# A change to a kernel

A Trainium2 kernel in raw Bass. Each change is traced through the code before it is run; then its result is given, and at the end why.

## The inputs

From the reference program:

~~~python
kernel_name = 'mk_pixart_resid_d2_seqx_r4_0a0f34'
~~~

The reference program's inputs, by name, type and shape:

~~~text
x: float32 [8, 256, 256]
ctx_1024: float32 [8, 120, 256]
condB_tau: float32 [8]
fside_BxS2_0: float32 [8, 120]
L0_xcond_Wq: float32 [256, 256]
L0_xcond_bq: float32 [256]
L0_xcond_Wk: float32 [256, 256]
L0_xcond_bk: float32 [256]
L0_xcond_Wv: float32 [256, 256]
L0_xcond_bv: float32 [256]
L0_xcond_Wo: float32 [256, 256]
L0_xcond_bo: float32 [256]
L0_ffn_ln1_g: float32 [256]
L0_ffn_ln1_b: float32 [256]
L0_ffn_ln2_g: float32 [256]
L0_ffn_ln2_b: float32 [256]
L0_ffn_wq: float32 [256, 256]
L0_ffn_bq: float32 [256]
L0_ffn_wk: float32 [256, 256]
L0_ffn_bk: float32 [256]
L0_ffn_wv: float32 [256, 256]
L0_ffn_bv: float32 [256]
L0_ffn_wo: float32 [256, 256]
L0_ffn_bo: float32 [256]
L0_ffn_gate_w: float32 [256, 8]
L0_ffn_gate_b: float32 [8]
L0_ffn_w1: float32 [8, 256, 1024]
L0_ffn_b1: float32 [8, 1024]
L0_ffn_w2: float32 [8, 1024, 256]
L0_ffn_b2: float32 [8, 256]
L1_xcond_Wq: float32 [256, 256]
L1_xcond_bq: float32 [256]
L1_xcond_Wk: float32 [256, 256]
L1_xcond_bk: float32 [256]
L1_xcond_Wv: float32 [256, 256]
L1_xcond_bv: float32 [256]
L1_xcond_Wo: float32 [256, 256]
L1_xcond_bo: float32 [256]
L1_ffn_Wc: float32 [256, 32, 4]
L1_ffn_bc: float32 [32, 4]
L1_ffn_W1: float32 [32, 4, 256, 32]
L1_ffn_b1: float32 [32, 4, 32]
L1_ffn_W2: float32 [32, 4, 256, 32]
L1_ffn_b2: float32 [32, 4, 256]
~~~

## The kernel

This version passes the check below. Parts that the changes do not touch are left out, as marked.

~~~python
from contextlib import ExitStack
import concourse.bass as bass
from concourse import mybir
from concourse.alu_op_type import AluOpType as ALU
F32 = mybir.dt.float32
BF = mybir.dt.bfloat16
I32 = mybir.dt.int32
U32 = mybir.dt.uint32
# ... lines 9 to 14 stand in the diff
NTILE = 23
EPS = 1e-5
QP = (0, 0, 0, 1, 1, 2)
KP = (0, 1, 2, 0, 1, 0)
T_KEYS = ((-3.01, -2.92, -2.8), (), (-3.03, -2.92, -2.8))
T_CROSS = (-3.7, -3.4, -2.95, -2.75, -2.5, -2.25)
# ... lines 21 to 23 left out
T_PROJECT = ((1.44, 1.82, 2.56), (1.28, 1.49, 1.66), (1.4, 1.65, 2.03))
T_AFTER = (2.1, 2.35, 2.67, 2.85, 3.35, 3.45)
T_FRONT = (2.1, 2.35, 2.6, 2.85, 3.1, 3.35)
# ... lines 27 to 33 stand in the diff
C_DESC, C_K128, C_J, C_TIE, C_TRI, C_BASE, C_E, C_P, C_TOK = 0, 8, 24, 47, 79, 143, 151, 159, 160
def layer(n):
    return n // NB
def cross(n):
    return layer(n) != 1
def units(n):
    return 4 if cross(n) else 8
def place(n, u):
# ... lines 42 to 47 stand in the diff
    tasks = []
    def task(times, *segments):
        tasks.append([times, list(segments), 0])
    for n in range(first, first + count):
        m, L = n - first, layer(n)
        e = EARLY[m] if m < 3 else m
        def at(times):
            return [(e if times[0] < -2 else m) + t for t in times]
        if cross(n):
            task(at(T_KEYS[L]), [("kp", n)], [("ks", n), ("vp", n)], [("kr", n), ("kd", n)])
            task(at(T_CROSS), [("na", n, 0)], [("nb", n, 0)], [("zt", n)], [("qp", n)], [("qs", n)], [("qd", n), ("of", n)])
        else:
            task(at(T_SELF), [("na", n, 0)], [("nb", n, 0), ("na", n, 1)], [("nb", n, 1)], [("zt", n)], [("qp", n)],
                 [("qs", n), ("kp", n)], [("qd", n), ("ks", n)], [("kr", n), ("kd", n), ("vp", n), ("of", n)])
        per = 4 if cross(n) else 8
        segments = []
        for qt in range(2):
            for u in range(per):
                segments.append(([("mh", n, 0)] if qt and u == 0 else []) + [("mx", n, qt * per + u)])
        segments += [[("mh", n, 1)], [("mt", n)]]
        task(at(even(2 * per + 3, *T_MAX[L])), *segments)
        task(at(T_PROJECT[L]), [("p0", n)], [("p1", n)], [("p2", n)])
        if L == 1:
            task(at(T_AFTER), [("na", n, 2), ("xy", n)], [("nb", n, 2), ("hs", n)], [("gt", n)], [("gl", n)], [("gr", n)],
                 [("gs", n)])
        if L == 2:
            task(at(T_FRONT), [("na", n, 3)], [("nb", n, 3)], [("ft", n)], [("fw", n)], [("fm", n)], [("fp", n)])
    for times, segments in others:
        task(times, *segments)
    tasks.sort(key=lambda t: t[0][0])
    out = []
    def sides(now):
        for t in tasks:
            times, segments, done = t
            while done < len(segments) and now >= times[min(done, len(times) - 1)]:
# ... lines 83 to 86 left out
        sides(k / 10)
    for n in range(first, first + count):
        m, U = n - first, units(n)
# ... lines 90 to 96 stand in the diff
    for k in range(48):
        sides(count + k / 8)
    for t in tasks:
# ... lines 100 to 102 left out
def order():
    out = [("in", 0), ("a0",), ("tb", 0)]
    out += pipeline(0, 16, [
        (T_LOADS, [[("ld", i)] for i in range(6)]),
        ((NB + 2.5,), [[("w3",)]]),
        (T_WEIGHTS, [[("ew", k)] for k in range(9)])])
    out += [("cnt",), ("fe", 0), ("fe", 1), ("fe", 2), ("ro", 0), ("fi", 0), ("ro", 1), ("own",)]
    for j in range(NTILE):
        if j + 2 < NTILE:
            out.append(("ro", j + 2))
        out.append(("be", j))
        if j + 1 < NTILE:
            out.append(("fi", j + 1))
        out.append(("se", j))
    out += [("a2",), ("tb", 2), ("wc",)]
    others = [([(EARLY[b] if b < 3 else b) + t for t in T_BEFORE], [[("bg", b)], [("ba", b)]]) for b in range(NB)]
    others.append(([NB + 0.05], [[("wt",)]]))
    for b in range(NB):
        t = max(NB + T_GATHER[0] + T_GATHER[1] * b, b + T_FRONT[-1] + 0.1)
        others.append(([t, t + T_GATHER[1] / 2], [[("gp", b, 0), ("gc", b, 0, 0), ("gc", b, 0, 1)],
# ... lines 123 to 125 left out
    for b in range(4):
        if b + 1 < 4:
            out.append(("e1", b + 1))
        out += [("e2", b, q) for q in range(8)]
    out.append(("tu", 0))
    for m in range(32):
        if m + 1 < 32:
            out.append(("tu", m + 1))
        out.append(("cm", m))
    return out
STEPS = order()
def ordinals():
    no = {}
    for what, *key in STEPS:
# ... lines 140 to 143 left out
def count(what, *key):
    return NO[what][key]
class Ring:
    def __init__(self, size, users):
        self.of, self.free = {}, {}
        users = list(users)
        for k, (step, left) in enumerate(users):
            self.of[step] = k % size
            self.free[step] = users[k - size][1] if k >= size else None
def bank_users():
    for what, *key in STEPS:
        s = (what, *key)
        if what in ("zt", "mx", "mt", "p1", "p2", "gt", "vp"):
            yield s, ({"zt": "z_turned", "mx": "max_done", "mt": "max_turned", "p1": "o_scaled", "p2": "resid",
                       "gt": "g_turned", "vp": "v_done"}[what], NO[what][tuple(key)])
        elif what in ("qp", "kp"):
            yield s, ("split_f", SPLIT[s] + 1)
        elif what == "gl":
            yield s, ("gate", 7 * (key[0] - 8) + 1)
        elif what == "gr":
            yield s, ("rank", 5 * (key[0] - 8) + 2)
        elif what == "ft":
            yield s, ("f_turned", 2 * (key[0] - 16) + 1)
        elif what == "fw":
            yield s, ("perm0", key[0] - 15)
        elif what == "fp":
            yield s, ("perm_turned", key[0] - 15)
        elif what == "cnt":
            yield s, ("rows_of", 1)
        elif what == "ro":
            yield s, ("zt_done", NO["ro"][tuple(key)])
        elif what == "be":
            yield (*s, 0), ("mid_a", key[0] + 1)
            yield (*s, 1), ("mid_b", key[0] + 1)
        elif what == "e1":
            yield s, ("up", key[0] + 1)
        elif what == "e2":
            yield s, ("down", 8 * key[0] + key[1] + 1)
        elif what == "tu":
            yield s, ("turned_b" if key[0] % 2 else "turned_a", key[0] // 2 + 1)
SPLIT = {s: k for k, s in enumerate(s for s in STEPS if s[0] in ("qp", "kp"))}
UNIT = {s[1:]: k for k, s in enumerate(s for s in STEPS if s[0] == "sc")}
BANKS = Ring(3, bank_users())
def score_users():
    for what, *key in STEPS:
        s = (what, *key)
        if what == "sc":
            yield s, (("exp", UNIT[tuple(key)] + 1),)
        elif what == "fi":
            yield s, (("up_a", key[0] + 1), ("up_b", key[0] + 1))
        elif what == "gp":
            yield s, (("sorted_a" if key[1] == 0 else "sorted_b", 2 * key[0] + 2),)
        elif what == "cm" and key[0] % 2 == 0:
            yield s, (("added", key[0] // 2 + 1),)
PAIRS = Ring(2, score_users())
NORM = {s[1:]: k for k, s in enumerate(s for s in STEPS if s[0] == "na")}
HT = Ring(2, [(s, ("logits", s[1] - 7) if s[0] == "gt" else ("choice", s[1] - 15)) for s in STEPS if s[0] in ("gt", "ft")])
class Gate:
    def __init__(self, engine, sems):
        self.engine, self.sems, self.passed = engine, sems, {}
    def wait_ge(self, name, value):
        if self.passed.get(name, 0) < value:
            self.engine.wait_ge(self.sems[name], value)
            self.passed[name] = value
    def free(self, signal):
# ... lines 209 to 214 stand in the diff
def build(nc, D, out, stack):
    hb = nc.dram_tensor("hb", (2048, 256), F32, kind="Internal").ap()
    ib = nc.dram_tensor("ib", (8 * CAP, 1), F32, kind="Internal").ap()
    yb = nc.dram_tensor("yb", (NTILE * 128, 256), F32, kind="Internal").ap()
    ones, lo_ap = D["ones"].bitcast(BF), D["lo"].bitcast(BF)
    xv = D["x"].rearrange("(t p) d -> p t d", p=128)
# ... lines 221 to 226 left out
    def size(shape, dt):
        n = 2 if dt == BF else 4
# ... lines 229 to 231 left out
    class Area:
        def __init__(self, start, end=nc.sbuf_usable_end):
            self.p, self.end = start, end
        def new(self, name, shape, dt=F32):
            t = at(name, shape, dt, self.p)
            self.p += size(shape, dt)
            assert self.p <= self.end, (name, self.p, self.end)
            return t
        def ring(self, name, count, shape, dt=F32):
            return [self.new(f"{name}{i}", shape, dt) for i in range(count)]
# ... lines 242 to 248 left out
    idb = g0.new("idb", [128, 128], BF)
    vec = g0.new("vec", [128, 160])
    cst = g0.new("cst", [128, 176])
    lo = g0.new("lo", [128, 2, 128], BF)
    mhalf = vec[:, 136:138]
    st = g0.ring("st", 3, [128, 2, 6])
    mvs = g0.ring("mv", 3, [128, 8])
# ... lines 256 to 259 left out
    hT = g0.ring("ghT", 2, [128, 2, 256])
    pos = g0.new("pos", [128, NT], I32)
    posf = g0.new("posf", [128, NT])
    ohb = g0.ring("ohb", 2, [128, 3, 8], BF)
    mx = g0.new("mx", [128, 2])
    rk = g0.new("rk", [128, 2, 8])
    carry = g0.ring("carry", 2, [128, 8])
    Wb = g0.ring("W_", 2, [128, 2560])
# ... lines 268 to 273 left out
    class Attention:
        def __init__(self, tag, ksw):
            s, m = Area(s_at, r_at), Area(r_at, r_end)
            self.ctx = Area(r_end - 8192, r_end).new(f"ctx{tag}", [128, 2, NB * CK])
            self.tb = s.new(f"tb{tag}", [128, 2, 8])
            self.dsx = s.new(f"dsx{tag}", [3, NB, CK], BF)
            self.Ub = s.ring(f"Ub{tag}_", 2, [128, 2, 2, 256])
            both = [(s.new(f"O{tag}_{i}", [128, 2, 256]), s.new(f"L{tag}_{i}", [64, 64])) for i in range(2)]
            self.O, self.Lr = [b[0] for b in both], [b[1] for b in both]
            self.nm = s.ring(f"nm{tag}_", 2, [128, 16])
            self.Mh = s.ring(f"Mh{tag}_", 4, [128, 32], BF)
            self.mT = s.ring(f"mT{tag}_", 2, [32, 256], BF)
            self.sel = s.new(f"sel{tag}", [64, 2, 4, 128])
            self.z = m.ring(f"z{tag}_", 2, [128, 2, 256])
            self.zT = m.ring(f"zT{tag}_", 2, [128, 2, 256])
# ... lines 289 to 300 stand in the diff
    AA, AB = Attention("a", 256), Attention("b", CK)
    def att(n):
        return AA if n < 16 else AB
# ... lines 304 to 310 left out
    w1 = Area(r_at).new("mw1", [128, 8, 2, 1024])
    w2 = Area(r_at + 65536).new("mw2", [128, 8, 8, 256])
# ... lines 313 to 331 left out
    zt = ma.ring("zt", 3, [128, 256])
    mzT = ma.ring("mzT", 2, [128, 2, 128])
    mid = ma.new("mid", [128, 1024])
    mdT = ma.new("mdT", [128, 8, 128])
    yt = ma.ring("yt", 3, [128, 256])
# ... lines 337 to 344 left out
    z2 = fz.new("z2", [128, NT, 256], BF)
    pT = fz.new("pT", [128, NT, 128], BF)
    Yz = fz.ring("Yz", 2, [128, 2, 256])
    z01 = at("z01", [128, NT, 2, 256], BF, y_at)
    BD = [at(f"BD{i}", [128, 8, 4, 64], F32, y_at + 8192 * i) for i in range(2)]
    c2 = ta.new("c2", [128, 2, 128])
    Tmp = ta.ring("etmp", 2, [128, 8, 64])
    Yn = ta.ring("Yn", 2, [128, 2, 256])
    names = ("idb va delta tb na nb split_m v_done max_done mh recip o_scaled resid gate rank cnt rows_of own up_b mid_b "
             "ysum back fz perm sorted_b up down turned_b added "
             "z_turned split_f max_turned exp u_copied g_turned zt_done up_a mid_a f_turned perm0 perm_turned sorted_a "
             "relu turned_a mhalf ohb0 rs split_r split_l offset xy y0 fr fl bd0 "
             "z_t proj v_t mx mt sc pv p1 p2 gt logits gr table ztr up_mm mid_t down_mm ft choice pt gp e1 e2 turn comb "
             "d_vec d_idf d_W0 d_W1 d_W2 d_gw d_cst d_lo d_zero d_h d_s d_w1 d_w2 d_i d_b2 d_wc d_v1 d_c2 d_out").split()
    names += [f"d_x{i}" for i in range(8)] + [f"d_g{i}" for i in range(8)] + [f"d_v2{b}" for b in range(3)]
    names += [f"d_{w}{i}" for w in "qkrm" for i in range(4)] + [f"d_{w}{i}" for w in "zy" for i in range(3)]
    names += ["d_o0", "d_o1"] + [f"d_{w}_{t}" for w in ("delta", "ctx", "ones", "dsx", "sel") for t in "ab"]
    sems = {name: stack.enter_context(nc.semaphore(f"s_{name}")) for name in names}
# ... lines 363 to 366 left out
    def pair(*step):
        return PS[PAIRS.of[step]]
# ... lines 369 to 373 left out
        return bass.IndirectOffsetOnAxis(ap=pos[:, n:n + 1].bitcast(U32), axis=0)
    def z_of(n):
# ... lines 376 to 387 stand in the diff
    def norm_io(n, i):
        b = n % NB
# ... lines 390 to 395 left out
        if (i == 0 and cross(n)) or i == 1:
            z = att(n).z[z_of(n) % 2]
            dst = [z[:, k, :] for k in range(2)]
        elif i == 3:
            dst = [Yz[b % 2][:, k, :] for k in range(2)]
        else:
            dst = ys
        return (xs if i in (0, 3) else ys), dst, ready
    def normed(n):
        return "nb", NB_AT[n, 0 if cross(n) else 1]
    def tensor(e):
        g = Gate(e, sems)
        def z_turn(n):
            z, b = att(n).z[z_of(n) % 2], bank("zt", n)
# ... lines 410 to 415 left out
            i.then_inc(sems["z_t"], 1)
        def project_in(what, n):
            A, W, b = att(n), LW[layer(n)], bank(what, n)
            w = W.q if what == "qp" else W.k
            if what == "kp" and cross(n):
                rhs, cols = A.ctx[:, :, CK * (n % NB):CK * (n % NB) + CK], CK
                g.wait_ge(f"d_ctx_{tag(n)}", 16)
            else:
                rhs, cols = A.zT[z_of(n) % 2], 256
                g.wait_ge("z_turned", z_of(n) + 1)
            g.wait_ge(f"d_W{layer(n)}", 16)
            g.free(BANKS.free[what, n])
            for half in range(2):
                for k in range(2):
                    i = e.matmul(b[:, 256 * half:256 * half + cols], w[:, k, 128 * half:128 * half + 128], rhs[:, k, :],
                                 start=k == 0, stop=k == 1)
            i.then_inc(sems["proj"], 1)
        def values_in(n):
            A, W, b = att(n), LW[layer(n)], bank("vp", n)
            if cross(n):
                lhs, m = [A.ctx[:, :, CK * (n % NB):CK * (n % NB) + CK]], CK
                g.wait_ge(f"d_ctx_{tag(n)}", 16)
            else:
                zT = A.zT[z_of(n) % 2]
                lhs, m = [zT[:, :, 0:128], zT[:, :, 128:256]], 128
            g.wait_ge(f"d_W{layer(n)}", 16)
            g.free(BANKS.free["vp", n])
            for kt in range(len(lhs)):
                for k in range(2):
                    i = e.matmul(b[0:m, 256 * kt:256 * kt + 256], lhs[kt][:, k, :], W.v[:, k, :], start=k == 0, stop=k == 1)
# ... lines 446 to 452 stand in the diff
            g.wait_ge(*landed("q", n))
            g.wait_ge(*landed("k", n))
            g.wait_ge(*landed("r", n))
            g.free(BANKS.free["mx", n, u])
            for j in range(heads):
                i = e.matmul(b[:, keys * j:keys * j + keys], Q[0:99, h0 + j, 128 * qt:128 * qt + 128], K[0:99, h0 + j, 0:keys],
                             start=True, stop=True)
            i.then_inc(sems["mx"], 1)
        def max_turn(n):
            A, b = att(n), bank("mt", n)
# ... lines 463 to 465 left out
            for qt in range(2):
                i = e.matmul(b[0:32, 128 * qt:128 * qt + 128], A.Mh[(2 * n + qt) % 4][:, :], idb[:, :], start=True, stop=True)
# ... lines 468 to 474 stand in the diff
                g.free(signal)
            for m, (half, gg, j) in enumerate(place(n, u)):
                for kt in range(tiles):
                    c, h = 256 * (tiles * m + kt), 2 * (4 * gg + j) + half
                    i = e.matmul(ps[0:keys, c:c + 256], K[0:101, h, keys * kt:keys * kt + keys], Q[0:101, h, :],
                                 start=True, stop=True)
# ... lines 481 to 493 stand in the diff
            i.then_inc(sems["pv"], 1)
        def sums_out(n):
            A, b = att(n), bank("p1", n)
            g.wait_ge(f"d_sel_{tag(n)}", 16)
            g.wait_ge("recip", count("p0", n))
            g.free(BANKS.free["p1", n])
            for half in range(2):
                for k in range(4):
                    i = e.matmul(b[:, 256 * half + 64 * k:256 * half + 64 * k + 64], A.sel[:, half, k, :], A.Lr[n % 2][:, :],
                                 start=True, stop=True)
            i.then_inc(sems["p1"], 1)
        def project_out(n):
            o, W, b = att(n).O[n % 2], LW[layer(n)], bank("p2", n)
            g.wait_ge("o_scaled", count("p1", n))
            g.free(BANKS.free["p2", n])
            for tt in range(2):
                for half in range(2):
                    i = e.matmul(b[:, 256 * tt:256 * tt + 256], o[:, half, 128 * tt:128 * tt + 128], W.o[:, half, :],
                                 start=half == 0, stop=half == 1)
# ... lines 513 to 554 left out
        def tile_up(j):
            ps, zz = pair("fi", j), mzT[j % 2]
            g.wait_ge("cnt", 10)
            expert[j] = e.value_load(te[0:1, j:j + 1], min_val=0, max_val=7)
            g.wait_ge("d_w1", 128)
# ... lines 560 to 562 left out
            for f in range(2):
                for k in range(2):
                    i = e.matmul(ps[:, 512 * f:512 * f + 512], zz[:, k, :],
                                 w1[:, bass.ds(expert[j], 1), k, 512 * f:512 * f + 512], start=k == 0, stop=k == 1)
# ... lines 567 to 575 left out
        def tile_down(j):
            g.wait_ge("d_w2", 128)
# ... lines 578 to 581 left out
            for f in range(8):
                i = e.matmul(U[:, 0:256], mdT[:, f, :], w2[:, bass.ds(expert[j], 1), f, :], start=f == 0, stop=f == 7)
# ... lines 584 to 607 left out
        def sort(b, k):
            ps, done = pair("gp", b, k), 4 * (count("gp", b, k) - 1)
# ... lines 610 to 656 left out
        def combine(m):
            half, ps = m % 2, pair("cm", m - m % 2)
            g.wait_ge("turned_b" if m % 2 else "turned_a", m // 2 + 1)
            if half == 0:
                for signal in PAIRS.free["cm", m] or ():
                    g.free(signal)
            for n in range(2):
                j = 2 * half + n
                i = e.matmul(ps[32 * j:32 * j + 32, 0:256], perm[:, 2 * m + n, :], Yn[m % 2][:, n, :], start=True, stop=True)
            i.then_inc(sems["comb"], 1)
        does = {"zt": z_turn, "qp": lambda n: project_in("qp", n), "kp": lambda n: project_in("kp", n), "vp": values_in,
                "mx": maxima, "mt": max_turn, "sc": scores, "pv": values, "p1": sums_out, "p2": project_out,
# ... lines 669 to 671 left out
        for what, *key in STEPS:
            if what in does:
                does[what](*key)
    def scalar(e):
        g = Gate(e, sems)
        def turned(b, dst, step, scale=None, bias=None):
            if scale is None:
                return e.activation(dst[:, :, :], b[:, :].rearrange("p (k n) -> p k n", k=2), ACT.Identity)
            g.wait_ge("d_vec", 16)
            for k in range(2):
                i = e.activation(dst[:, k, :], b[:, 256 * k:256 * k + 256], ACT.Identity, bias=vcol(bias + k),
                                 scale=vcol(scale + k))
            return i
        def z_turn(n):
            k = z_of(n)
            g.wait_ge("z_t", k + 1)
            if k >= 2:
                before = Z_STEPS[k - 2]
                if cross(before):
                    g.wait_ge("proj", SPLIT["qp", before] + 1)
                else:
                    g.wait_ge("v_t", count("vp", before))
            norm = (V_G1, V_B1) if layer(n) == 1 else ()
            turned(bank("zt", n), att(n).zT[k % 2], n, *norm).then_inc(sems["z_turned"], 1)
        def project_in(what, n):
            A, b, k, L = att(n), bank(what, n), SPLIT[what, n], layer(n)
            cols = CK if what == "kp" and cross(n) else 256
            hi, f32 = A.sp3[k % 4][:, 0, :, 0:cols], A.tq[k % 2][:, :, 0:cols]
            if what == "qp" and cross(n):
                g.wait_ge("tb", 2 if L == 0 else 4)
# ... lines 702 to 706 left out
            g.wait_ge("proj", k + 1)
            for dst in (hi, f32):
                if dst is f32:
                    g.wait_ge("split_r", k - 1)
                    g.wait_ge("delta", 4 if n < 16 else 8)
                for half in range(2):
                    src = b[:, 256 * half:256 * half + cols]
                    if what == "qp" and cross(n):
                        i = e.activation(dst[:, half, :], src, ACT.Identity, bias=A.tb[:, half, n % NB:n % NB + 1],
                                         scale=vcol(V_TAU + n % NB))
                    else:
                        i = e.activation(dst[:, half, :], src, ACT.Identity,
                                         bias=vcol((V_BQ if what == "qp" else V_BK)[L] + half))
            i.then_inc(sems["split_f"], 1)
        def max_turn(n):
            g.wait_ge("mt", n + 1)
            if n >= 2:
                g.wait_ge(*landed("m", n - 2))
# ... lines 725 to 738 stand in the diff
                             ACT.Identity).then_inc(sems["u_copied"], 1)
        def gate_turn(n):
            g.wait_ge("gt", n - 7)
# ... lines 742 to 751 left out
        def tile_up(j):
            g.wait_ge("mid_t", 2 * j)
            g.wait_ge("up_mm", j + 1)
            e.activation(mid[:, 0:512], pair("fi", j)[:, 0:512], ACT.Identity).then_inc(sems["up_a"], 1)
# ... lines 756 to 777 left out
            e.activation(pT[:, two(n - 16), :], bank("fp", n)[:, 0:256].rearrange("p (t s) -> p t s", t=2),
                         ACT.Identity).then_inc(sems["perm_turned"], 1)
# ... lines 780 to 786 stand in the diff
        def sets_up(b):
            g.wait_ge("bd0", 2)
# ... lines 789 to 799 left out
        does = {"zt": z_turn, "qp": lambda n: project_in("qp", n), "kp": lambda n: project_in("kp", n), "mt": max_turn,
                "sc": scores, "pv": values, "gt": gate_turn, "ro": tile_in, "fi": tile_up, "be": tile_turn,
                "ft": front_turn, "fw": front_choice, "fp": perm_turn, "gc": sort, "e1": sets_up, "tu": turn}
        for what, *key in STEPS:
            if what in does:
                does[what](*key)
    def vector(e):
        g = Gate(e, sems)
        def copy_in(_):
# ... lines 809 to 815 stand in the diff
            e.tensor_copy(A.dsp[:, 0, :], A.dr).then_inc(sems["delta"], 1)
            g.wait_ge("delta", k + 1)
# ... lines 818 to 825 left out
        def query_bias(L):
            g.wait_ge("d_vec", 16)
            for half in range(2):
                e.tensor_scalar(att(8 * L).tb[:, half, :], vec[:, V_TAU:V_TAU + 8], vcol(V_BQ[L] + half), None,
                                ALU.mult).then_inc(sems["tb"], 1)
        def norm_stats(n, i):
            k = NORM[n, i]
            r = k % 3
            src, _, ready = norm_io(n, i)
            g.wait_ge(*ready)
            g.wait_ge("nb", k - 2)
            for t in range(2):
                e.bn_stats(st[r][:, t, :], src[t]).then_inc(sems["na"], 1)
# ... lines 839 to 843 left out
        def norm_apply(n, i):
            k = NORM[n, i]
            r = k % 3
            src, dst, _ = norm_io(n, i)
            if (i == 0 and cross(n)) or i == 1:
                g.wait_ge("z_t", z_of(n) - 1)
# ... lines 850 to 856 left out
            for t in range(2):
                o = e.tensor_scalar(dst[t], src[t], mv[r][:, t, 0:1], rs[r][:, t:t + 1], ALU.subtract, ALU.mult)
            o.then_inc(sems["nb"], 1)
        def split_mid(what, n):
            A, k = att(n), SPLIT[what, n]
            cols = CK if what == "kp" and cross(n) else 256
            g.wait_ge("split_r", k + 1)
            e.tensor_copy(A.sp3[k % 4][:, 1, :, 0:cols], A.rq[k % 2][:, :, 0:cols]).then_inc(sems["split_m"], 1)
# ... lines 865 to 876 stand in the diff
        def maxima(n, u):
            A, b = att(n), bank("mx", n, u)
            heads, keys = (4, CK) if cross(n) else (2, 256)
            qt, h0 = u // (16 // heads), u % (16 // heads) * heads
            g.wait_ge("mx", count("mx", n, u))
            if h0 == 0:
                g.wait_ge("mh", 2 * (2 * n + qt - 1))
            e.tensor_reduce(A.nm[qt][:, h0:h0 + heads], b[:, 0:heads * keys].rearrange("p (h s) -> p h s", h=heads),
                            AX.X, ALU.max, negate=True).then_inc(sems["max_done"], 1)
        def max_split(n, qt):
            A, k = att(n), 2 * n + qt
            mh, nm = A.Mh[k % 4], A.nm[qt]
            heads = 4 if cross(n) else 2
            g.wait_ge("max_done", count("mx", n, (qt + 1) * (16 // heads) - 1))
# ... lines 891 to 894 left out
        def sums_inverse(n):
            l = att(n).Lr[n % 2]
            g.wait_ge(f"d_o{n % 2}", 32 * (n // 2 + 1))
            e.reciprocal(l[:, :], l[:, :]).then_inc(sems["recip"], 1)
        def sums_out(n):
            o = att(n).O[n % 2]
            g.wait_ge("p1", count("p1", n))
            e.tensor_tensor(o[:, :, :], o[:, :, :], bank("p1", n)[:, :].rearrange("p (h q) -> p h q", h=2),
                            ALU.mult).then_inc(sems["o_scaled"], 1)
        def project_out(n):
            res = (x if cross(n) else y)[:, two(n % NB), :]
            g.wait_ge("offset", count("of", n))
            g.wait_ge("p2", count("p2", n))
# ... lines 908 to 1004 left out
        def tile_up(j):
            g.wait_ge("mid_t", 2 * j)
            g.wait_ge("up_mm", j + 1)
            e.tensor_copy(mid[:, 512:1024], pair("fi", j)[:, 512:1024]).then_inc(sems["up_b"], 1)
# ... lines 1009 to 1038 left out
            e.tensor_reduce(gmx[:, :], pc, AX.X, ALU.max).then_inc(sems["perm"], 1)
            g.wait_ge("perm", 3 * b + 2)
            e.tensor_tensor(pc, pc, over(gmx[:, :], 32, 2), ALU.is_equal).then_inc(sems["perm"], 1)
# ... lines 1042 to 1048 stand in the diff
        def sets_up(b):
            g.wait_ge("p2", 24)
            g.wait_ge("offset", 24)
# ... lines 1052 to 1067 left out
        def combine(m):
            if m % 2:
                t = m // 2
                g.wait_ge("comb", m + 1)
                e.tensor_tensor(x[:, t, :], x[:, t, :], pair("cm", m - 1)[:, 0:256], ALU.add).then_inc(sems["added"], 1)
        does = {"in": copy_in, "a0": lambda: ones_and_delta(AA, "a"), "a2": second_attention, "tb": query_bias,
                "na": norm_stats, "nb": norm_apply, "qs": lambda n: split_mid("qp", n), "ks": lambda n: split_mid("kp", n),
                "vp": values_in, "mx": maxima, "mh": max_split, "p0": sums_inverse, "p1": sums_out, "p2": project_out,
# ... lines 1076 to 1078 left out
        for what, *key in STEPS:
            if what in does:
                does[what](*key)
    def gpsimd(e):
        g = Gate(e, sems)
        def constants(_):
# ... lines 1085 to 1097 left out
        def split_rest(what, n):
            A, k = att(n), SPLIT[what, n]
            cols = CK if what == "kp" and cross(n) else 256
            hi, f32, r = A.sp3[k % 4][:, 0, :, 0:cols], A.tq[k % 2][:, :, 0:cols], A.rq[k % 2][:, :, 0:cols]
            if k >= 2:
                g.wait_ge("split_l", LOW[SPLITS[k - 2]] + 1)
            g.wait_ge("split_f", k + 1)
            e.tensor_tensor(r, f32, hi, ALU.subtract).then_inc(sems["split_r"], 1)
        def split_low(what, n):
            A, k = att(n), SPLIT[what, n]
            cols = CK if what == "kp" and cross(n) else 256
            mid_, low = A.sp3[k % 4][:, 1, :, 0:cols], A.sp3[k % 4][:, 2, :, 0:cols]
            g.wait_ge("split_m", LOW[what, n] + 1)
            e.tensor_tensor(low, A.rq[k % 2][:, :, 0:cols], mid_, ALU.subtract).then_inc(sems["split_l"], 1)
        def offset(n):
            res = (x if cross(n) else y)[:, two(n % NB), :]
# ... lines 1114 to 1116 left out
        def add_y(n):
            b = n - 8
            g.wait_ge("resid", count("p2", n))
# ... lines 1120 to 1132 left out
        def fetch(j):
            g.wait_ge("rows_of", 1)
            g.wait_ge("d_h", 128)
            at_ = bass.IndirectOffsetOnAxis(ap=rows_of[:, j:j + 1].bitcast(U32), axis=0)
            e.indirect_dma_start(zt[j % 3][:, :], None, hb, at_).then_inc(sems[f"d_z{j % 3}"], 16)
# ... lines 1138 to 1162 left out
        does = {"in": constants, "ld": loads, "na": norm_stats, "qp": lambda n: split_rest("qp", n),
                "kp": lambda n: split_rest("kp", n), "qs": lambda n: split_low("qp", n), "ks": lambda n: split_low("kp", n),
                "of": offset, "xy": add_y, "gs": scatter, "cnt": table, "fe": fetch, "ro": tile_in, "bg": gather_back,
                "ft": front_turn, "fw": front_choice, "ex": clear}
        for what, *key in STEPS:
            if what in does:
                does[what](*key)
    def sync(e):
# ... lines 1171 to 1173 left out
        def load_weights(L):
            e.dma_start(LW[L].all[:, :], D[f"W{L}"]).then_inc(sems[f"d_W{L}"], 16)
        def first_loads(_):
            e.dma_start(vec[:, 0:133], D["vec"]).then_inc(sems["d_vec"], 16)
            load_x(0)
            e.dma_start(idf[:, :], D["idf"]).then_inc(sems["d_idf"], 16)
            load_weights(0)
# ... lines 1181 to 1189 stand in the diff
                e.dma_start(A.dsx[i:i + 1, :, :], A.dsp[:, i, :]).then_inc(sems[f"d_dsx_{t}"], 16)
            e.dma_start(A.sel[:, :, :, :], D["sel"]).then_inc(sems[f"d_sel_{t}"], 16)
        def first_attention():
# ... lines 1193 to 1201 left out
        def loads(i):
            if i < 4:
                load_x(i + 2)
            elif i == 4:
                load_x(6)
                load_x(7)
                e.dma_start(gw[:, :, :], D["gw"]).then_inc(sems["d_gw"], 16)
                e.dma_start(cst[:, :], D["cst"]).then_inc(sems["d_cst"], 16)
# ... lines 1210 to 1213 left out
                e.dma_start(ibv, y[:, 0, 0:128]).then_inc(sems["d_zero"], 16)
        def send(what, n):
            k = SPLIT[what + "p", n]
# ... lines 1217 to 1243 stand in the diff
            if (half, gg, j) == (1, 1, 3):
                ub, s = A.Ub[n % 2], sems[f"d_o{n % 2}"]
                g.wait_ge("p2", n - 1)
# ... lines 1247 to 1249 left out
        def third_weights():
            g.wait_ge("p2", 8)
            g.wait_ge("offset", 8)
            g.wait_ge("v_done", count("vp", 7))
            load_weights(2)
        def rows_out(n):
# ... lines 1256 to 1276 stand in the diff
            g.wait_ge("offset", 16)
            e.dma_start(b2[:, :, :], D["b2"]).then_inc(sems["d_b2"], 16)
        def tile_down(j):
            g.wait_ge("ysum", j + 1)
            e.dma_start(yb[128 * j:128 * j + 128, :], yt[j % 3][:, :]).then_inc(sems[f"d_y{j % 3}"], 16)
# ... lines 1282 to 1288 stand in the diff
        def last_weights():
            g.wait_ge("p2", 24)
            g.wait_ge("offset", 24)
            g.wait_ge("v_done", count("vp", 23))
            e.dma_start(c2[:, :, :], D["c2"]).then_inc(sems["d_c2"], 16)
            g.wait_ge("sorted_a", 16)
            g.wait_ge("sorted_b", 16)
            for b in (1, 2):
                e.dma_start(v2[:, 8 * b:8 * b + 8, :], D["v2"][:, 8 * b:8 * b + 8, :]).then_inc(sems[f"d_v2{b}"], 16)
# ... lines 1298 to 1302 left out
        does = {"in": first_loads, "a0": first_attention, "a2": second_attention, "ld": loads, "qd": lambda n: send("q", n),
                "kd": lambda n: send("k", n), "kr": key_rows, "mt": max_rows, "pv": values, "w3": third_weights,
                "hs": rows_out, "ew": expert_weights, "cnt": table, "se": tile_down, "wc": choice_weights,
                "wt": set_weights, "ex": last_weights, "cm": combine}
        for what, *key in STEPS:
# ... lines 1308 to 1316 left out
def program(nc, D, out):
    with ExitStack() as stack:
        build(nc, D, out, stack)
def _layouts(i):
    import numpy as np
    f = np.float32
    A = {}
# ... lines 1324 to 1328 left out
    def cols(w):
# ... lines 1330 to 1341 left out
    for n in ("L0_xcond", "L0_ffn", "L1_xcond"):
        if n == "L0_ffn":
            sets.append((i[n + "_wq"], i[n + "_wk"], i[n + "_wv"], i[n + "_wo"],
                         i[n + "_bq"], i[n + "_bk"], i[n + "_bv"], i[n + "_bo"]))
        else:
            sets.append((i[n + "_Wq"].T, i[n + "_Wk"].T, i[n + "_Wv"].T, i[n + "_Wo"].T,
                         i[n + "_bq"], i[n + "_bk"], i[n + "_bv"], i[n + "_bo"]))
    vec = []
    for l, (q, k, v, o, bq, bk, bv, bo) in enumerate(sets):
        A[f"W{l}"] = np.ascontiguousarray(np.concatenate(
            [kin(cols(q)), kin(cols(k)), kin(v), rows(o), bc(bv), bc(bo)], axis=1))
# ... lines 1353 to 1362 left out
    A["ones"] = np.repeat(np.array([0x3F803F80, 0], np.uint32), 3).repeat(8192).reshape(6, 8192).view(f)
# ... lines 1364 to 1370 left out
    A["mw1"] = np.ascontiguousarray(i["L0_ffn_w1"].reshape(8, 2, 128, 1024).transpose(0, 2, 1, 3))
    A["mw2"] = np.ascontiguousarray(i["L0_ffn_w2"].reshape(8, 8, 128, 256).transpose(0, 2, 1, 3))
# ... lines 1373 to 1387 left out
def kernel(**inputs):
# ... lines 1389 to 1393 left out
    A = _layouts(i)
    arrays = {f"in_{k}": v for k, v in A.items()}
    D = {k: nc.dram_tensor(f"in_{k}", v.shape, mybir.dt.from_np(v.dtype), kind="ExternalInput").ap()
# ... lines 1397 to 1401 left out
~~~

## The check

Each version is built for the chip and then run in the instruction-level simulator with its race detector on. The run must end, and the outputs must be finite and agree with the reference within bounds. A version can fail by a data race, a semaphore race, a deadlock, NaN or inf, wrong values, a read of memory that it has not written, or a refusal by the build. The simulator fills memory that was never written with NaN and refuses most reads of bytes that still belong to an earlier tile. The race detector takes semaphore waits and drains, with what follows from them, as order. Queue order serves between TensorE's matmuls and transposes, except in the row-tile case below; on another engine it does not order a compute instruction's write after an earlier compute instruction's read, whatever the distance. It also counts as data races, when nothing orders them, two engines on one PSUM bank and 32-partition quadrant, reads included; two matmuls from different row tiles of one tiling mode into one bank and quadrant; and two Pool instructions in which different Q7 cores both read or both write the same 16 partitions, the cores being counted from each operand's start partition. A wait on an engine's compute instruction covers its earlier compute instructions. Most reads of SBUF or PSUM bytes last written under another tensor's name are refused, padding included.

## Change 1, to the kernel above

~~~diff
--- before.py
+++ after.py
@@ -9,6 +9,8 @@
 ACT = mybir.ActivationFunctionType
 AX = mybir.AxisListType
 NT = 16
+SL = 3
+NP = 4
 NB = 8
 CK = 120
 CAP = 2048
@@ -27,7 +29,7 @@
 T_GATHER = (-0.0149, 0.25)
 T_BEFORE = (-4.8, -3.95)
 T_LOADS = (-3.2, -1.5, -0.5, 0.5, 1.0, 1.6)
-T_WEIGHTS = (13.3, 13.6, 13.9, 14.2, 14.4, 14.6, 14.8, 15.1, 15.4)
+T_WEIGHTS = (13.3, 13.6, 13.9, 14.0, 14.2, 14.4, 15.1, 15.3, 15.6)
 V_BQ, V_BK = (0, 4, 8), (2, 6, 10)
 V_G1, V_B1, V_G2, V_B2 = 12, 14, 16, 18
 V_TAU, V_BC, V_BM1, V_BF1, V_GB = 20, 28, 29, 61, 125
@@ -42,6 +44,8 @@
     hg = u if cross(n) else u // 2
     js = range(4) if cross(n) else (2 * (u % 2), 2 * (u % 2) + 1)
     return [(hg // 2, hg % 2, j) for j in js]
+def slot(n):
+    return (n + 2) % SL
 def pipeline(first, count, others):
     def even(pieces, lo, hi):
         return [lo + (hi - lo) * i / pieces for i in range(pieces)]
@@ -90,7 +94,9 @@
         for h in range(2 * U):
             if h % 2 == 0:
                 out.append(("sc", n, h // 2))
-            elif h > 1:
+            elif cross(n) and h > 1:
+                out.append(("pv", n, h // 2 - 1))
+            elif not cross(n) and h % 4 == 1 and h > 1:
                 out.append(("pv", n, h // 2 - 1))
             sides(m + (h + 1) / (2 * U))
         out.append(("pv", n, U - 1))
@@ -209,6 +215,8 @@
         if signal is not None:
             self.wait_ge(*signal)
 SPLITS = list(SPLIT)
+PVS = [s[1:] for s in STEPS if s[0] == "pv"]
+PV_OF = [next(k + 1 for k, (n, u) in enumerate(PVS) if UNIT[n, u] >= unit) for unit in range(len(UNIT))]
 LOW = {(s[0][0] + "p", s[1]): k for k, s in enumerate(s for s in STEPS if s[0] in ("qs", "ks"))}
 NB_AT = {s[1:]: k + 1 for k, s in enumerate(s for s in STEPS if s[0] == "nb")}
 Z_STEPS = [s[1] for s in STEPS if s[0] == "zt"]
@@ -289,12 +297,12 @@
             self.tq = m.ring(f"tq{tag}_", 2, [128, 2, 256])
             self.rq = m.ring(f"rq{tag}_", 2, [128, 2, 256])
             self.sp3 = m.ring(f"sp{tag}_", 4, [128, 3, 2, 256], BF)
-            self.stacks = m.new(f"QK{tag}", [128, 4, 4096 + 16 * ksw], BF)
-            self.Qs = [self.stacks[:, i, 0:4096].rearrange("p (h n) -> p h n", h=16) for i in range(4)]
-            self.Ks = [self.stacks[:, i, 4096:].rearrange("p (h n) -> p h n", h=16) for i in range(4)]
+            self.stacks = m.new(f"QK{tag}", [128, SL, 4096 + 16 * ksw], BF)
+            self.Qs = [self.stacks[:, i, 0:4096].rearrange("p (h n) -> p h n", h=16) for i in range(SL)]
+            self.Ks = [self.stacks[:, i, 4096:].rearrange("p (h n) -> p h n", h=16) for i in range(SL)]
             self.ksw = ksw
-            self.Va = m.ring(f"Va{tag}_", 4, [128, 1 if ksw == CK else 2, 16, 32])
-            self.P = m.ring(f"P{tag}_", 3, [128, 1024])
+            self.Va = m.ring(f"Va{tag}_", SL, [128, 1 if ksw == CK else 2, 16, 32])
+            self.P = m.ring(f"P{tag}_", NP, [128, 1024])
             assert m.p <= r_end - (8192 if ksw != CK else 131072 - 98304)
             self.dr, self.dr1 = self.tq[0][0:8, 0, 0:CK], self.tq[1][0:8, 0, 0:CK]
             self.dsp = self.sp3[0][0:8, :, 0, 0:CK]
@@ -376,12 +384,12 @@
         return count("zt", n) - 1
     def landed(what, n):
         per = {"q": 96, "k": 96, "m": 16, "r": 16}[what]
-        uses = n // 4 + 1
+        uses = n // SL + 1
         if what == "r":
-            uses = len([s for s in STEPS if s[0] == "kr" and s[1] <= n and s[1] % 4 == n % 4 and s[1] not in range(12, 16)])
-        return f"d_{what}{n % 4}", per * uses
+            uses = len([s for s in STEPS if s[0] == "kr" and s[1] <= n and slot(s[1]) == slot(n) and s[1] not in range(8 + SL, 16)])
+        return f"d_{what}{slot(n)}", per * uses
     def ended(n):
-        return "pv", UNIT[n, units(n) - 1] + 1
+        return "pv", PV_OF[UNIT[n, units(n) - 1]]
     def split_landed(k):
         what, n = SPLITS[k]
         return landed(what[0], n)
@@ -446,7 +454,7 @@
             i.then_inc(sems["v_t"], 1)
         def maxima(n, u):
             A, b = att(n), bank("mx", n, u)
-            Q, K = A.Qs[n % 4], A.Ks[n % 4]
+            Q, K = A.Qs[slot(n)], A.Ks[slot(n)]
             heads, keys = (4, CK) if cross(n) else (2, 256)
             qt, h0 = u // (16 // heads), u % (16 // heads) * heads
             g.wait_ge(f"d_ones_{tag(n)}", 32)
@@ -468,7 +476,7 @@
             i.then_inc(sems["mt"], 1)
         def scores(n, u):
             A, ps = att(n), pair("sc", n, u)
-            Q, K = A.Qs[n % 4], A.Ks[n % 4]
+            Q, K = A.Qs[slot(n)], A.Ks[slot(n)]
             keys, tiles = (CK, 1) if cross(n) else (128, 2)
             g.wait_ge(*landed("m", n))
             for signal in PAIRS.free["sc", n, u] or ():
@@ -481,13 +489,16 @@
             i.then_inc(sems["sc"], 1)
         def values(n, u):
             A, unit = att(n), UNIT[n, u]
-            V, p = A.Va[n % 4], A.P[unit % 3]
+            V, p = A.Va[slot(n)], A.P[unit % NP]
             keys, tiles = (CK, 1) if cross(n) else (128, 2)
             g.wait_ge("v_done", count("vp", n))
             g.wait_ge("exp", unit + 1)
             g.wait_ge("u_copied", 2 * n + place(n, u)[0][0])
-            for m, (half, gg, j) in enumerate(place(n, u)):
-                for kt in range(tiles):
+            heads = [(p, m, at_) for m, at_ in enumerate(place(n, u))]
+            if tiles == 2:
+                heads = [(A.P[(unit - 1) % NP], m, at_) for m, at_ in enumerate(place(n, u - 1))] + heads
+            for kt in range(tiles):
+                for p, m, (half, gg, j) in heads:
                     c = 256 * (tiles * m + kt)
                     i = e.matmul(U[32 * j:32 * j + 32, 256 * gg:256 * gg + 256], V[0:keys, kt, 8 * half + 4 * gg + j, :],
                                  p[0:keys, c:c + 256], start=kt == 0, stop=kt == tiles - 1)
@@ -725,14 +736,15 @@
             e.activation(att(n).mT[n % 2][:, :], bank("mt", n)[0:32, 0:256], ACT.Identity).then_inc(sems["max_turned"], 1)
         def scores(n, u):
             unit = UNIT[n, u]
-            keys, p, ps = CK if cross(n) else 128, att(n).P[unit % 3], pair("sc", n, u)
+            keys, p, ps = CK if cross(n) else 128, att(n).P[unit % NP], pair("sc", n, u)
             g.wait_ge("sc", unit + 1)
-            g.wait_ge("pv", unit - 2)
+            if unit >= NP:
+                g.wait_ge("pv", PV_OF[unit - NP])
             e.activation(p[0:keys, :], ps[0:keys, :], ACT.Exp, scale=0.25).then_inc(sems["exp"], 1)
         def values(n, u):
             half, gg, j = place(n, u)[-1]
             if (gg, j) == (1, 3):
-                g.wait_ge("pv", UNIT[n, u] + 1)
+                g.wait_ge("pv", PV_OF[UNIT[n, u]])
                 if half == 0 and n >= 2:
                     g.wait_ge(f"d_o{n % 2}", 32 * (n // 2))
                 e.activation(att(n).Ub[n % 2][:, :, half, :], U[:, :].rearrange("p (g q) -> p g q", g=2),
@@ -780,7 +792,7 @@
         def sort(b, k, c):
             if k == 0:
                 g.wait_ge("gp", 4 * count("gp", b, k))
-                g.wait_ge("pv", len(UNIT))
+                g.wait_ge("pv", len(PVS))
                 dst = G[:, k, :, 8 * b:8 * b + 8].rearrange("p s (t a c) -> p c a t s", a=2, c=2)
                 src = pair("gp", b, k)[:, :].rearrange("p (c a t s) -> p c a t s", c=2, a=2, t=2)
                 e.activation(dst[:, c], src[:, c], ACT.Identity).then_inc(sems["sorted_a"], 1)
@@ -809,7 +821,7 @@
             g.wait_ge("d_idf", 16)
             e.tensor_copy(idb[:, :], idf[:, :]).then_inc(sems["idb"], 1)
         def ones_and_delta(A, t):
-            for i in range(4):
+            for i in range(SL):
                 e.memset(A.Va[i][:, :, :, 1:32:2], 1.0).then_inc(sems["va"], 1)
             k = 0 if t == "a" else 4
             g.wait_ge(f"d_delta_{t}", 16)
@@ -865,12 +877,12 @@
         def values_in(n):
             A, W, b = att(n), LW[layer(n)], bank("vp", n)
             m, tiles = (CK, 1) if cross(n) else (128, 2)
-            g.wait_ge("va", 4 if n < 16 else 8)
-            if n >= 4:
-                g.wait_ge(*ended(n - 4))
+            g.wait_ge("va", SL if n < 16 else 2 * SL)
+            if n >= SL:
+                g.wait_ge(*ended(n - SL))
             g.wait_ge("v_t", count("vp", n))
             for kt in range(tiles):
-                i = e.tensor_tensor(A.Va[n % 4][0:m, kt, :, 0:32:2],
+                i = e.tensor_tensor(A.Va[slot(n)][0:m, kt, :, 0:32:2],
                                     b[0:m, 256 * kt:256 * kt + 256].rearrange("p (h r) -> p h r", r=16),
                                     W.bv[0:m, :].rearrange("p (h r) -> p h r", r=16), ALU.add)
             i.then_inc(sems["v_done"], 1)
@@ -1042,7 +1054,7 @@
         def sort(b, k, c):
             if k == 1:
                 g.wait_ge("gp", 4 * count("gp", b, k))
-                g.wait_ge("pv", len(UNIT))
+                g.wait_ge("pv", len(PVS))
                 dst = G[:, k, :, 8 * b:8 * b + 8].rearrange("p s (t a c) -> p c a t s", a=2, c=2)
                 src = pair("gp", b, k)[:, :].rearrange("p (c a t s) -> p c a t s", c=2, a=2, t=2)
                 e.tensor_copy(dst[:, c], src[:, c]).then_inc(sems["sorted_b"], 1)
@@ -1181,9 +1193,9 @@
         def attention_loads(A, t, delta):
             e.dma_start(A.dr, D["delta"]).then_inc(sems[f"d_delta_{t}"], 16)
             e.dma_start(A.ctx[:, :, :], D["ctx"]).then_inc(sems[f"d_ctx_{t}"], 16)
-            e.dma_start(A.stacks[96:99, :, 0:4096], ones[0:3, :].rearrange("p (s n) -> p s n", s=4)
+            e.dma_start(A.stacks[96:99, :, 0:4096], ones[0:3, 0:4096 * SL].rearrange("p (s n) -> p s n", s=SL)
                         ).then_inc(sems[f"d_ones_{t}"], 16)
-            e.dma_start(A.stacks[99:101, :, 4096:], ones[0:2, 0:64 * A.ksw].rearrange("p (s n) -> p s n", s=4)
+            e.dma_start(A.stacks[99:101, :, 4096:], ones[0:2, 0:16 * SL * A.ksw].rearrange("p (s n) -> p s n", s=SL)
                         ).then_inc(sems[f"d_ones_{t}"], 16)
             g.wait_ge("delta", delta)
             for i in range(3):
@@ -1217,27 +1229,27 @@
             cols = CK if what == "k" and cross(n) else 256
             dst, parts = (att(n).Qs, QP) if what == "q" else (att(n).Ks, KP)
             b3 = att(n).sp3[k % 4]
-            if n >= 4:
-                g.wait_ge(*ended(n - 4))
+            if n >= SL:
+                g.wait_ge(*ended(n - SL))
             g.wait_ge("split_l", LOW[what + "p", n] + 1)
             for i, p in enumerate(parts):
-                e.dma_start(dst[n % 4][16 * i:16 * i + 16, :, 0:cols], b3[:, p, :, 0:cols]).then_inc(sems[f"d_{what}{n % 4}"], 16)
+                e.dma_start(dst[slot(n)][16 * i:16 * i + 16, :, 0:cols], b3[:, p, :, 0:cols]).then_inc(sems[f"d_{what}{slot(n)}"], 16)
         def key_rows(n):
-            if 12 <= n < 16:
+            if 8 + SL <= n < 16:
                 return
-            if n >= 4:
-                g.wait_ge(*ended(n - 4))
+            if n >= SL:
+                g.wait_ge(*ended(n - SL))
             if cross(n):
                 g.wait_ge(f"d_dsx_{tag(n)}", 48)
                 src, cols = over(att(n).dsx[:, n % NB, :], 16, 1), CK
             else:
                 src, cols = ones[3:6, 0:4096].rearrange("p (h n) -> p h n", h=16), 256
-            e.dma_start(att(n).Ks[n % 4][96:99, :, 0:cols], src).then_inc(sems[f"d_r{n % 4}"], 16)
+            e.dma_start(att(n).Ks[slot(n)][96:99, :, 0:cols], src).then_inc(sems[f"d_r{slot(n)}"], 16)
         def max_rows(n):
-            if n >= 4:
-                g.wait_ge(*ended(n - 4))
+            if n >= SL:
+                g.wait_ge(*ended(n - SL))
             g.wait_ge("max_turned", n + 1)
-            e.dma_start(att(n).Qs[n % 4][99:101, :, :], att(n).mT[n % 2][:, :]).then_inc(sems[f"d_m{n % 4}"], 16)
+            e.dma_start(att(n).Qs[slot(n)][99:101, :, :], att(n).mT[n % 2][:, :]).then_inc(sems[f"d_m{slot(n)}"], 16)
         def values(n, u):
             A = att(n)
             half, gg, j = place(n, u)[-1]
@@ -1256,21 +1268,27 @@
             g.wait_ge("nb", NB_AT[n, 2])
             e.dma_start(hv[:, two(n - 8), :], y[:, two(n - 8), :]).then_inc(sems["d_h"], 16)
         def expert_weights(k):
-            if k < 8:
-                if k == 0:
-                    g.wait_ge("z_t", z_of(15) + 1)
-                    g.wait_ge("v_t", count("vp", 15))
-                elif k == 1:
-                    g.wait_ge("split_l", len([s for s in SPLITS if s[1] < 16]))
-                elif k == 2:
-                    for n in range(12, 16):
-                        g.wait_ge(*landed("q", n))
-                        g.wait_ge(*landed("k", n))
-                g.wait_ge(*ended((11, 11, 11, 12, 12, 13, 13, 14)[k]))
-                e.dma_start(w1[:, k, :, :], D["mw1"][k]).then_inc(sems["d_w1"], 16)
-            else:
-                g.wait_ge(*ended(15))
-                for i in range(8):
+            if k == 0:
+                g.wait_ge("z_t", z_of(15) + 1)
+                g.wait_ge("v_t", count("vp", 15))
+            elif k == 1:
+                g.wait_ge("split_l", len([s for s in SPLITS if s[1] < 16]))
+            elif k == 2:
+                for n in range(16 - SL, 16):
+                    g.wait_ge(*landed("q", n))
+                    g.wait_ge(*landed("k", n))
+            elif k == 3:
+                g.wait_ge("proj", SPLIT["kp", 7] + 1)
+                g.wait_ge("v_t", count("vp", 7))
+                for i in (5, 6, 7):
+                    e.dma_start(w2[:, i, :, :], D["mw2"][i]).then_inc(sems["d_w2"], 16)
+            if k > 3:
+                g.wait_ge(*ended((13, 13, 14, 14, 15)[k - 4]))
+            if k != 3:
+                i = k if k < 3 else k - 1
+                e.dma_start(w1[:, i, :, :], D["mw1"][i]).then_inc(sems["d_w1"], 16)
+            if k == 8:
+                for i in range(5):
                     e.dma_start(w2[:, i, :, :], D["mw2"][i]).then_inc(sems["d_w2"], 16)
         def table():
             g.wait_ge("p2", 16)
@@ -1282,7 +1300,7 @@
         def choice_weights():
             e.dma_start(wc[:, :, :], D["wc"]).then_inc(sems["d_wc"], 16)
         def set_weights():
-            g.wait_ge("pv", len(UNIT))
+            g.wait_ge("pv", len(PVS))
             e.dma_start(v1[:, :, :, :], D["v1"]).then_inc(sems["d_v1"], 16)
             for q in (0, 24):
                 e.dma_start(v2[:, q:q + 8, :], D["v2"][:, q:q + 8, :]).then_inc(sems["d_v20"], 16)
~~~

### Trace

1. The diff, hunk by hunk:
   - Constants `SL = 3`, `NP = 4`; `T_WEIGHTS` retimed; new `slot(n) = (n + 2) % SL`.
   - `pipeline`: self layers emit `pv` once per two units.
   - `PVS` and `PV_OF` map a unit to its `pv` count.
   - `Attention`: 3 stacks, 3 `Va`, 4 `P`.
   - `landed`, `ended`: per-slot counts of `d_q/d_k/d_m/d_r`; `ended` goes through `PV_OF`.
   - TensorE `maxima`, `scores`, `values`: slots, paired units, kt outermost.
   - ScalarE: `P[unit % NP]`, waits on `pv`.
   - `sort`, `set_weights`: `len(PVS)`.
   - VectorE: `va` counts 3 and 6; `values_in` waits `ended(n - SL)`.
   - Sync: ones rows, sends, key rows and max rows wait `ended(n - SL)`; `expert_weights` reordered, with w2[5..7] loaded early.

2. Slot counts. `slot` gives 2,0,1,2,... for n = 0,1,2,3. n = 13: slot 0, users 1,4,7,10,13, and 13//3+1 = 5. n = 15: slot 2, users 0,3,...,15, count 6. Key rows: self heads 8, 9, 10 fill slots 1, 2, 0, and 11..15 are skipped; `range(8 + SL, 16)` excludes the same ones. Counts agree.

3. Space for `a`, offsets from r_at: z, zT, tq and rq 4096 each, sp3 12288, total 28672. Stacks 3 × 16384 end at 77824, Va 3 × 4096 at 90112, P 4 × 4096 at 106496. The old total was 122880 and met the same assert. For `b`: 28672 + 36096 + 6144 + 16384 = 87296, old 97280. Both shrink.

4. Do the early weights overwrite live bytes? w1[i] lies at 8192·i and w2[i] at 65536 + 8192·i. w2[5..7] starts at 106496, past P. Its last 8 KiB can be `ctx`, whose readers are `kp` and `vp` of n < 8, closed by the `proj` and `v_t` waits. w1[3], w1[4] touch slot 0 and the end of sp3: `ended(13)`, with the sp3 sends covered by the `landed` waits at k = 2. w1[5], w1[6] reach slot 1: `ended(14)`. w1[7] reaches slot 2: `ended(15)`. w2[0..4] is issued after that wait. Each of `d_w1`, `d_w2` gets 8 × 16 = 128.

5. Paired `pv`. In a self layer U = 8; h = 5, 9, 13 give `pv` units 1, 3, 5 and the tail gives 7. Each handles u-1 and u with `exp` at unit+1, covering both. The ScalarE write of unit k waits for the `pv` covering k-4. For unit 4 of a head that is the `pv` of unit 1, emitted at h = 5 before sc 4 at h = 8. kt outermost leaves `start` on kt = 0 over several 32-partition blocks j in one bank. A pair such as units 0 and 1 has one (half, gg) and js 0..3, hence four different 32-partition quadrants, so one start does not clear another's bits in its quadrant; the two kt of a head still accumulate.

6. The reuse distance fell from 4 to 3. Does each `ended(n - SL)` wait still come after its `pv` in step order? `pipeline` emits `sc`/`pv` of head n during times m to m+1 and runs `sides(m + (h + 1) / (2 * U))`. The last `("pv", n, U - 1)` comes after `sides(m + 1)`. So in the first pipeline `ended(n-3)` is emitted after every side step due by time n-2. In the old code `ended(n-4)` followed those due by n-3.

7. The waiter on VectorE: `T_KEYS[0] = (-3.01, -2.92, -2.8)`, unchanged, with segments `[("kp", n)], [("ks", n), ("vp", n)], [("kr", n), ("kd", n)]`. `vp` of n sits at n-2.92. That was just past n-3 and is now well before n-2. VectorE `values_in` executes `g.wait_ge(*ended(n - SL))` and only then adds and increments `v_done`.

8. Waiting early is harmless if TensorE can reach that `pv` alone. Does TensorE need `v_done` of this `vp` first? `BANKS = Ring(3, bank_users())` makes each user wait for the signal of the user three before it, and `vp` is a bank user whose signal is `v_done`.

9. Take n = 6 (layer 0, no `EARLY` shift since m ≥ 3). `vp 6` is due at 3.08. The wait is `ended(3)`, that is `("pv", 3, 3)`, emitted after `sides(4.0)`. Bank users due between them:
   - `qp 6`: 6 - 2.75 = 3.25
   - `p2` of head 1: 1 + 2.56 = 3.56
   - `p1` of head 2: 2 + 1.82 = 3.82
   - `kp 7`: 7 - 3.01 = 3.99

   Even with no `mx` steps among them, `p1` of head 2 is the third user after `vp 6` and takes its bank. `sums_out` on TensorE calls `g.free(BANKS.free["p1", n])`, which here waits for `v_done` at `count("vp", 6)`. Any `mx` step in between only moves the reuse to an earlier step. `T_MAX` is left out but cannot remove these four.

10. The cycle: TensorE stands at or before `p1` of head 2, waiting for `v_done` of `vp 6`. VectorE stands in `values_in(6)`, waiting for the `pv` count of `("pv", 3, 3)`. That matmul is later in TensorE's own instruction stream, and the instructions sit in one in-order stream. `PV_OF` gives cross units their own `pv`, so no earlier increment can satisfy it. Nothing else increments `v_done` or `pv`.

11. Could an earlier head already be stuck? For n = 3, `vp` is at 0.08 and waits for `ended(0)` after `sides(1.0)`. `qp 3` (0.25) and `kp 4` (0.99) lie in between, and one more bank step, such as an `mx`, suffices. Its exact place depends on the omitted `T_MAX`. The case n = 6 needs none of that.

12. The sync queue shows the same shortening: `kr n` at n-2.8 waits for a `pv` at n-2. Whether it closes a second cycle through `maxima` depends on `T_MAX`. With distance 4 the same arithmetic gave n-3 < n-2.92, which fits the passing code.

13. Weighing: slot counts, space, weight overlays and paired accumulation closed. The VectorE/TensorE cycle of steps 9 and 10 rests on printed times and ring rules and does not depend on the schedule. The forecast is a deadlock in the first layer, by head 6 at the latest.

Verdict before the run: it deadlocks (chance of passing: 5 in 100).

### Result

The version deadlocked.

~~~text
DeadlockException: Deadlock detected!
simulate(): machine quiescent with 45 timeline(s) still parked — deadlock:
  core 0 I-12489: parked on SemWait { wait: SyncWait { sync_type: semaphore, id: 104, ant_name: Some("s_na"), wait_mode: sem_ge_imm, wait_value: Some(25), wait_reg: None }, receive_overhead_ns: 35 }
  core 0 I-13176: parked on SemWait { wait: SyncWait { sync_type: semaphore, id: 161, ant_name: Some("s_pv"), wait_mode: sem_ge_imm, wait_value: Some(4), wait_reg: None }, receive_overhead_ns: 0 }
  core 0 I-380: parked on SemWait { wait: SyncWait { sync_type: semaphore, id: 107, ant_name: Some("s_v_done"), wait_mode: sem_ge_imm, wait_value: Some(4), wait_reg: None }, receive_overhead_ns: 29 }
[cut]
~~~

## Trying a fix

Steps 9 to 11 found it, at head 3 already: `s_v_done` 4 is `count("vp", 3)`, which TensorE's bank reuse awaits, and `s_pv` 4 is `ended(0)`, which VectorE awaits in `values_in(3)`. `s_na` 25 is likely downstream; the message is cut. Reuse steps need a place after time n-2, self heads included.

~~~diff
--- before.py
+++ after.py
@@ -58,10 +58,13 @@
         def at(times):
             return [(e if times[0] < -2 else m) + t for t in times]
+        def freed(times):
+            times = at(times)
+            return times if m < SL else times[:-1] + [max(times[-1], m - SL + 1.02)]
         if cross(n):
-            task(at(T_KEYS[L]), [("kp", n)], [("ks", n), ("vp", n)], [("kr", n), ("kd", n)])
-            task(at(T_CROSS), [("na", n, 0)], [("nb", n, 0)], [("zt", n)], [("qp", n)], [("qs", n)], [("qd", n), ("of", n)])
+            task(freed(T_KEYS[L]), [("kp", n)], [("ks", n)], [("vp", n), ("kr", n), ("kd", n)])
+            task(freed(T_CROSS), [("na", n, 0)], [("nb", n, 0)], [("zt", n)], [("qp", n)], [("qs", n)], [("qd", n), ("of", n)])
         else:
-            task(at(T_SELF), [("na", n, 0)], [("nb", n, 0), ("na", n, 1)], [("nb", n, 1)], [("zt", n)], [("qp", n)],
-                 [("qs", n), ("kp", n)], [("qd", n), ("ks", n)], [("kr", n), ("kd", n), ("vp", n), ("of", n)])
+            task(freed(T_SELF), [("na", n, 0)], [("nb", n, 0), ("na", n, 1)], [("nb", n, 1)], [("zt", n)], [("qp", n)],
+                 [("qs", n), ("kp", n)], [("ks", n)], [("qd", n), ("kr", n), ("kd", n), ("vp", n), ("of", n)])
         per = 4 if cross(n) else 8
         segments = []
@@ -70,5 +73,5 @@
                 segments.append(([("mh", n, 0)] if qt and u == 0 else []) + [("mx", n, qt * per + u)])
         segments += [[("mh", n, 1)], [("mt", n)]]
-        task(at(even(2 * per + 3, *T_MAX[L])), *segments)
+        task([max(t, m - SL + 1.02) for t in at(even(2 * per + 3, *T_MAX[L]))], *segments)
         task(at(T_PROJECT[L]), [("p0", n)], [("p1", n)], [("p2", n)])
         if L == 1:
~~~

From the fourth head of each pipeline on, `vp`, `kr`, `kd` and `qd` come after the `pv` they await, and maxima after those sends; earlier heads have no open reuse wait. `ks` stays ahead of the next `kp`, so the split rings still advance. Counts and space are unchanged. The risk is in left-out times, chiefly `T_SELF`, `T_MAX` and `EARLY`, and in a fault behind the deadlock; passing is the likelier outcome. Chance of passing: 73 in 100.

The patched version passed the check.

The run confirms that the deadlock is gone; the patched version was not run on a chip. It cures the fault: `vp` now follows the awaited `pv`, and the waits stay. It gives up part of the early lead of `vp`, `kr`, `kd` and `qd`. The floors on `T_SELF` and `T_MAX` guard against left-out times; no run shows that they are needed.

## Why change 1 failed

The rule comes from the code: each engine's stream is in order, so a refill must not await a release that another engine emits only after a step needing that refill. Before the change, distance 4 put the awaited `pv` just after n - 3, ahead of `vp` at n - 2.92. A chip would hang too (not run): the Trainium skill's page on debugging hangs names unsatisfiable semaphore waits as a cause.

The trace in hindsight. Steps 6 to 8 decided it, and they hold. Step 1 errs in one item that played no part: the loads of the ones rows in `attention_loads` only change their extent with `SL` and do not wait for `ended(n - SL)`. The worked case in steps 9 and 10 is sound arithmetic but is not the one met: head 6 would show `v_done` 7. The result settles step 11's doubt: some bank step whose time is left out did come in between. Step 12's doubt about the sync queue stays open, since the patched version moves those steps together with `vp`; its pass agrees with the closed points of step 13.

To carry over. When a change lowers the number of buffers in a statically ordered multi-engine kernel, check for each refill that the awaited release is emitted before any step of the same engine's stream which waits for that refill, directly or through another ring such as the PSUM banks.
